# A change to a kernel

A Trainium2 kernel in Tile for eight cores. Each change is traced through the code before it is run; then its result is given, and at the end why.

## The reference

~~~python
import numpy as np
import jax
import jax.numpy as jnp
def _softmax(x, axis=-1):
    return jax.nn.softmax(x, axis=axis)
def _gelu(x):
    return jax.nn.gelu(x, approximate=True)
def _silu(x):
    return jax.nn.silu(x)
def _sigmoid(x):
    return jax.nn.sigmoid(x)
def _layernorm(x, axis=-1, eps=1e-05):
    m = jnp.mean(x, axis=axis, keepdims=True)
    v = jnp.var(x, axis=axis, keepdims=True)
    return (x - m) / jnp.sqrt(v + eps)
def _scatter_add(tgt, idx, src, axis=0):
    return tgt.at[idx].add(src)
def _segment_sum(src, seg, n):
    return jax.ops.segment_sum(src, seg, n)
kernel_name = 'mk_adj_preln_d4_adj_r2_d4028e'
def setup_float32(seed: int=0):
    np.random.seed(seed)
    _w = jnp.asarray
    def _rec_inputs():
        import jax
        import jax.numpy as jnp
        _gk = jax.random.key(0)
        x = -0.0005207 + 1.001 * jax.random.normal(jax.random.fold_in(_gk, 1), (3327, 256), jnp.float32)
        _a = jax.random.bernoulli(jax.random.fold_in(_gk, 2), 0.00961827, (3327, 3327))
        _af = _a.astype(jnp.float32)
        adj = _af
        return (x, adj)
    x, adj = _rec_inputs()
    def _L0_gnn_setup():
        import jax, jax.numpy as jnp
        import numpy as np
        ALPHA = 0.2
        NEG_INF = -1000000000000.0
        key = jax.random.key(0)
        k1, k2, k3, k4, k5 = jax.random.split(key, 5)
        N, F = (2048, 256)
        inp = jax.random.normal(k1, (N, F), dtype=jnp.float32)
        adj = jax.random.randint(k2, (N, N), 0, 2).astype(jnp.float32)
        W = jax.random.normal(k3, (F, F), dtype=jnp.float32) * (1.414 / np.sqrt(F))
        a = jax.random.normal(k4, (2 * F, 1), dtype=jnp.float32) * 0.05
        wtrans = jax.random.normal(k5, (2 * F, F), dtype=jnp.float32) * (1.414 / np.sqrt(1.5 * F))
        return {'inp': inp, 'adj': adj, 'W': W, 'a': a, 'wtrans': wtrans}
    _L0_gnn_all = _L0_gnn_setup()
    _L0_gnn_in = {k: v for k, v in _L0_gnn_all.items() if k in ('W', 'a', 'wtrans')}
    del _L0_gnn_all
    def _L1_gnn_setup():
        import jax, jax.numpy as jnp
        import numpy as np
        N = 4096
        DIN = 256
        DOUT = 256
        key = jax.random.key(0)
        k1, k2, k3 = jax.random.split(key, 3)
        x = jax.random.normal(k1, (N, DIN), dtype=jnp.float32)
        adj = jax.random.uniform(k2, (N, N), dtype=jnp.float32)
        W = jax.random.normal(k3, (DIN, DOUT), dtype=jnp.float32) * (1.0 / np.sqrt(DIN))
        b = jnp.zeros((DOUT,), dtype=jnp.float32)
        return {'x': x, 'adj': adj, 'W': W, 'b': b}
    _L1_gnn_all = _L1_gnn_setup()
    _L1_gnn_in = {k: v for k, v in _L1_gnn_all.items() if k in ('W', 'b')}
    del _L1_gnn_all
    def _L2_gnn_setup():
        import jax, jax.numpy as jnp
        import numpy as np
        def _bin_sign(v):
            return jnp.sign(v)
        def _bin_sign_z(v):
            return jnp.maximum(jnp.sign(v), 0.0)
        key = jax.random.key(0)
        k1, k2, k3 = jax.random.split(key, 3)
        N, D_IN, D_OUT = (4096, 256, 256)
        x = jax.random.normal(k1, (N, D_IN), dtype=jnp.float32)
        support = jax.random.uniform(k2, (N, N), dtype=jnp.float32)
        weight = jax.random.normal(k3, (D_OUT, D_IN), dtype=jnp.float32)
        return {'x': x, 'support': support, 'weight': weight}
    _L2_gnn_all = _L2_gnn_setup()
    _L2_gnn_in = {k: v for k, v in _L2_gnn_all.items() if k in ('weight',)}
    del _L2_gnn_all
    def _L3_gnn_setup():
        import jax, jax.numpy as jnp
        import numpy as np
        N = 5000
        IN_F = 256
        OUT_F = 256
        key = jax.random.key(0)
        k1, k2, k3 = jax.random.split(key, 3)
        x = jax.random.normal(k1, (N, IN_F), dtype=jnp.float32)
        adj = jax.random.uniform(k2, (N, N), dtype=jnp.float32)
        stdv = 1.0 / np.sqrt(OUT_F)
        weight = jax.random.uniform(k3, (IN_F, OUT_F), dtype=jnp.float32, minval=-stdv, maxval=stdv)
        t = jnp.ones((1,), dtype=jnp.float32)
        return {'x': x, 'adj': adj, 't': t, 'weight': weight}
    _L3_gnn_all = _L3_gnn_setup()
    _L3_gnn_in = {k: v for k, v in _L3_gnn_all.items() if k in ('t', 'weight')}
    del _L3_gnn_all
    return {'x': x, 'adj': adj, 'L0_gnn_W': _L0_gnn_in['W'], 'L0_gnn_a': _L0_gnn_in['a'], 'L0_gnn_wtrans': _L0_gnn_in['wtrans'], 'L1_gnn_W': _L1_gnn_in['W'], 'L1_gnn_b': _L1_gnn_in['b'], 'L2_gnn_weight': _L2_gnn_in['weight'], 'L3_gnn_t': _L3_gnn_in['t'], 'L3_gnn_weight': _L3_gnn_in['weight']}
def reference_float32(x, adj, L0_gnn_W, L0_gnn_a, L0_gnn_wtrans, L1_gnn_W, L1_gnn_b, L2_gnn_weight, L3_gnn_t, L3_gnn_weight):
    import jax
    import jax.numpy as jnp
    def _L0_gnn_ref(inp, adj, W, a, wtrans):
        import jax, jax.numpy as jnp
        import numpy as np
        ALPHA = 0.2
        NEG_INF = -1000000000000.0
        F_out = W.shape[1]
        h = inp @ W
        Wh1 = h @ a[:F_out, :]
        Wh2 = h @ a[F_out:, :]
        e = jax.nn.leaky_relu(Wh1 + Wh2.T, ALPHA)
        mask = adj > 0
        attention = jax.nn.softmax(jnp.where(mask, e, NEG_INF), axis=1)
        negative_attention = -jax.nn.softmax(jnp.where(mask, -e, NEG_INF), axis=1)
        h_prime = attention @ inp
        h_prime_negative = negative_attention @ inp
        h_prime_double = jnp.concatenate([h_prime, h_prime_negative], axis=1)
        new_h_prime = h_prime_double @ wtrans
        return jax.nn.elu(new_h_prime)
    def _L1_gnn_ref(x, adj, W, b):
        import jax, jax.numpy as jnp
        import numpy as np
        N = 4096
        DIN = 256
        DOUT = 256
        rowsum = adj.sum(axis=1)
        d_inv_sqrt = jnp.where(rowsum > 0, rowsum ** (-0.5), 0.0)
        normalized_adj = d_inv_sqrt[:, None] * adj * d_inv_sqrt[None, :]
        support = normalized_adj @ x
        out = support @ W + b
        return jax.nn.relu(out)
    def _L2_gnn_ref(x, support, weight):
        import jax, jax.numpy as jnp
        import numpy as np
        def _bin_sign(v):
            return jnp.sign(v)
        def _bin_sign_z(v):
            return jnp.maximum(jnp.sign(v), 0.0)
        bw = _bin_sign(weight)
        ba = _bin_sign_z(x)
        xw = ba @ bw.T
        out = support @ xw
        return jax.nn.relu(out)
    def _L3_gnn_ref(x, adj, t, weight):
        import jax, jax.numpy as jnp
        import numpy as np
        N = 5000
        IN_F = 256
        OUT_F = 256
        ts = t[0]
        support = x @ weight
        return (1.0 - ts) * support + ts * (adj @ support)
    h = jnp.maximum(_layernorm(x, axis=-1), 0.0)
    x = x + _L0_gnn_ref(h, adj, L0_gnn_W, L0_gnn_a, L0_gnn_wtrans)
    h = jnp.maximum(_layernorm(x, axis=-1), 0.0)
    x = x + _L1_gnn_ref(h, adj, L1_gnn_W, L1_gnn_b)
    h = jnp.maximum(_layernorm(x, axis=-1), 0.0)
    x = x + _L2_gnn_ref(h, adj, L2_gnn_weight)
    h = jnp.maximum(_layernorm(x, axis=-1), 0.0)
    x = x + _L3_gnn_ref(h, adj, L3_gnn_t, L3_gnn_weight)
    return x
_drawn_inputs = setup_float32
def setup_float32(seed=0):
    import zlib
    import numpy as np
    out = dict(_drawn_inputs(seed))
    spreads = {'L1_gnn_b': (0.0, 0.1)}
    factors = {}
    for name, (base, spread) in spreads.items():
        noise = np.random.default_rng([zlib.crc32(name.encode()), seed]).standard_normal(out[name].shape)
        drawn = base * np.exp(spread * noise) if base else spread * noise
        out[name] = jnp.asarray(drawn.astype(out[name].dtype))
    for name, factor in factors.items():
        out[name] = (out[name] * factor).astype(out[name].dtype)
    return out
def setup_inputs():
    return {k: jnp.asarray(v).astype(jnp.bfloat16) for k, v in setup_float32(0).items()}
def reference(**inputs):
    out = reference_float32(**{k: v.astype(jnp.float32) for k, v in inputs.items()})
    return jax.tree.map(lambda v: v.astype(jnp.bfloat16), out)
~~~

## The kernel

This version passes the check below.

~~~python
from contextlib import ExitStack
from concourse import bass, mybir
from concourse.masks import make_identity
ALU = mybir.AluOpType
ACT = mybir.ActivationFunctionType
AX = mybir.AxisListType
BF = mybir.dt.bfloat16
F32 = mybir.dt.float32
I32 = mybir.dt.int32
N = 3327
D = 256
OWN = 416
NT = 4
SZ = [112, 112, 96, 96]
OFF = [0, 112, 224, 320]
KN = [7, 7, 6, 6]
K0 = [0, 7, 14, 20]
NK = 26
TAIL = 12
SH = 2
RING = 6
PW = 416 + SH
EPS = 1e-5
GROUPS = [list(range(8))]
def input_shard_spec():
    return {}
def kernel(tc, ins, outs):
    nc = tc.nc
    x, adj, out = ins["x"], ins["adj"], outs[0]
    with (
        tc.sbuf_pool(name="sb", bufs=1) as sb,
        tc.sbuf_pool(name="wk", bufs=2) as wk,
        tc.psum_pool(name="ps", bufs=1) as ps,
    ):
        def acc_tile(t, shape, dt, nm):
            return ps.tile(shape, dt, name=nm, tag=f"acc{t}")
        def z_tile(shape, dt, nm):
            return ps.tile(shape, dt, name=nm, tag="z", bufs=2)
        def m_tile(shape, dt, nm):
            return ps.tile(shape, dt, name=nm, tag="m", bufs=2)
        def load_rows(eng, pid, dst, src, f, t):
            body = bass.AP(src, 0, [[NK * f, 128], [f, NK - 1], [1, f]])
            kn = KN[t] - (t == 3)
            rows = body[bass.ds(pid * 16, 16), K0[t]:K0[t] + kn, :].rearrange("p a f -> a p f")
            eng.dma_start(out=dst[0:16 * kn, t, 0:f], in_=rows)
            if t == 3:
                tail = bass.AP(src, (NK - 1) * f, [[NK * f, 127], [1, f]])
                last = (pid * OWN + (OWN - 1)) % N
                eng.dma_start(out=dst[80:95, t, 0:f], in_=tail[bass.ds(pid * 16, 15), :])
                eng.dma_start(out=dst[95:96, t, 0:f], in_=src[bass.ds(last, 1), :])
        front = ExitStack()
        front.enter_context(tc.manual_schedule())
        W0 = sb.tile([128, 2, D], BF, name="W0")
        abc = sb.tile([128, 2, D], BF, name="abc")
        xin = sb.tile([128, NT, D], BF, name="xin")
        A = sb.tile([128, NT, 3328], BF, name="A")
        idf = sb.tile([128, 128], F32, name="idf")
        idb = sb.tile([128, 128], BF, name="idb")
        epst = sb.tile([128, 1], F32, name="epst")
        m1t = sb.tile([128, 1], F32, name="m1t")
        onesW = sb.tile([128, 34], BF, name="onesW")
        onesA, onesR = onesW[:, 2:34], onesW[:, 0:32]
        U2B = sb.tile([128, NK, 32], BF, name="U2B")
        sel = sb.tile([128, 3], F32, name="sel")
        mv = sb.tile([128, NT, 2], F32, name="mv")
        wh1 = sb.tile([128, NT], F32, name="wh1")
        T = sb.tile([128, NK, OWN], BF, name="T")
        PM = sb.tile([128, 2 * NK + RING, PW], BF, name="PM")
        MP, MM = PM[:, 0:NK], PM[:, NK:2 * NK]
        PX = sb.tile([128, NK + RING, OWN], BF, name="PX")
        rxA = sb.tile([128, NK, D + 2], BF, name="rxA")
        rxB = sb.tile([128, NK, D], BF, name="rxB")
        hM = sb.tile([128, NK, D], BF, name="hM")
        warm = hM[:, 0:2, :].rearrange("p k f -> p (k f)")
        nc.vector.memset(warm, 0.0)
        nc.gpsimd.memset(A[:, :, N:N + 1], 0.0)
        nc.scalar.dma_start(out=W0[:], in_=ins["L0_gnn_W"][:, :].rearrange("(b p) f -> p b f", p=128))
        nc.scalar.dma_start(out=abc[:], in_=ins["L0_gnn_a"][:, :].rearrange("(w f) o -> (o w) f", w=2).partition_broadcast(128))
        pid_s = nc.sync.partition_id()
        pid_a = nc.scalar.partition_id()
        pid_g = nc.gpsimd.partition_id()
        load_rows(nc.sync, pid_s, A, adj, N, 0)
        load_rows(nc.scalar, pid_a, xin, x, D, 1)
        load_rows(nc.sync, pid_s, xin, x, D, 0)
        load_rows(nc.sync, pid_s, xin, x, D, 2)
        load_rows(nc.gpsimd, pid_g, xin, x, D, 3)
        for t in range(1, NT):
            load_rows(nc.sync, pid_s, A, adj, N, t)
        nc.scalar.preload_act_table_set("natural_log_exp_and_others")
        def keep_warm(n):
            w = z_tile([128, 512], F32, "warmup")
            for _ in range(n):
                nc.tensor.matmul(w[:], lhsT=warm[:, 0:128], rhs=warm, start=True, stop=True)
        keep_warm(8)
        make_identity(nc, idf[:])
        nc.vector.memset(epst[:], EPS)
        nc.vector.memset(m1t[:], -1.0)
        nc.vector.memset(onesW[:], 0.0)
        nc.vector.memset(onesW[:, 2:3], 1.0)
        nc.vector.memset(mv[:], 1.0)
        nc.gpsimd.memset(wh1[:], 0.0)
        nc.gpsimd.memset(U2B[:], 0.0)
        nc.gpsimd.memset(MP[:, :, 0:1], 1.0)
        nc.gpsimd.memset(MP[:, :, 1:2], 0.0)
        nc.gpsimd.affine_select(out=MP[:, NK - 1, 0:1], in_=MP[:, NK - 1, 0:1], compare_op=ALU.is_ge, fill=0.0, base=126, pattern=[[0, 1]], channel_multiplier=-1)
        class Exchange:
            def __init__(self, dst, w):
                self.dst, self.w = dst, w
                self.es = ExitStack()
                self.cc = self.es.enter_context(tc.collective(replica_groups=GROUPS, shared_outs=[dst[:]], sems=NT))
                self.inc = [0] * NT
            def view(self, t):
                return self.dst[:, K0[t]:K0[t] + KN[t], 0:self.w]
            def send(self, t, src):
                self.inc[t] = self.cc.remote_dma_broadcast_einops(
                    self.view(t), src[:SZ[t], 0:self.w], remote_sem=self.cc.sems[t],
                    repeat="R (a p) f -> S (R p) a f", sizes={"p": 16})
            def finish(self):
                for t in range(NT):
                    self.cc.wait_inc(self.cc.sems[t], self.inc[t], acquire=[self.view(t)])
                self.es.close()
        def cols(t):
            return slice(SH + OFF[t], SH + OFF[t] + SZ[t])
        trs = {}
        def transposes(t, tj, tag):
            s = SZ[t]
            At = A[:s, t, :].rearrange("i (P k) -> i k P", k=NK)
            alloc = {"z": z_tile, "m": m_tile}.get(tag) or (lambda *a: acc_tile(tag, *a))
            pt = alloc([128, KN[tj], s], BF, f"tr{t}_{tj}")
            for a in range(KN[tj]):
                nc.tensor.matmul(pt[:, a, :], lhsT=At[:, K0[tj] + a, :], rhs=idb[:s, :s], is_transpose=True, start=True, stop=True)
            trs[t, tj] = pt
        def evac(t, tj, act=False):
            dst = T[:, K0[tj]:K0[tj] + KN[tj], OFF[t]:OFF[t] + SZ[t]]
            if act:
                nc.scalar.copy(dst, trs[t, tj][:])
            else:
                nc.vector.tensor_copy(dst, trs[t, tj][:])
        def mask(t, tj, eng=None):
            ks = slice(K0[tj], K0[tj] + KN[tj])
            (eng or nc.vector).tensor_scalar(out=MP[:, ks, cols(t)], in0=T[:, ks, OFF[t]:OFF[t] + SZ[t]], scalar1=0.0, scalar2=None, op0=ALU.is_gt)
        def strip_sum(pd, c, first, final, ones, src):
            nc.tensor.matmul(pd[32 * c:32 * c + 32, :], lhsT=ones, rhs=src, start=first, stop=final, tile_position=(0, 32 * c), skip_group_check=True)
        def stat(t):
            st = wk.tile([128, 6], F32, name="st")
            nc.vector.bn_stats(out=st[:SZ[t]], in_=xin[:SZ[t], t, :])
            nc.vector.bn_aggr(out=mv[:SZ[t], t, :], in_=st[:SZ[t]])
        lnv = sb.tile([128, NT], F32, name="lnv")
        rstd = sb.tile([128, NT], F32, name="rstd")
        nmr = sb.tile([128, NT], F32, name="nmr")
        mine0 = sb.tile([128, NT, D + 2], BF, name="mine0")
        own2 = sb.tile([128, NT], F32, name="own2")
        wab = sb.tile([128, 2, D], F32, name="wab")
        def inv_std(p):
            nc.scalar.activation(out=lnv[:, p], in_=mv[:, p, 1], func=ACT.Ln, bias=epst[:])
            nc.scalar.activation(out=rstd[:, p], in_=lnv[:, p], func=ACT.Exp, scale=-0.5)
        def shift(p):
            nc.vector.scalar_tensor_tensor(out=nmr[:, p], in0=mv[:, p, 0], scalar=-1.0, in1=rstd[:, p], op0=ALU.mult, op1=ALU.mult)
        def h0(t):
            s = SZ[t]
            nc.scalar.activation(out=mine0[:s, t, 0:D], in_=xin[:s, t, :], func=ACT.Relu, scale=rstd[:s, t:t + 1], bias=nmr[:s, t:t + 1])
        def dot(t, w, out):
            s = SZ[t]
            junk = wk.tile([128, D], F32, name="junk")
            nc.vector.tensor_tensor_reduce(out=junk[:s], in0=mine0[:s, t, 0:D], in1=wab[:s, w, :], scale=1.0, scalar=0.0, op0=ALU.mult, op1=ALU.add, accum_out=out[:s, t:t + 1])
        def split(p, s):
            hi, lo = mine0[:s, p, D], mine0[:s, p, D + 1]
            nc.vector.tensor_copy(hi, own2[:s, p])
            nc.vector.tensor_tensor(out=lo, in0=own2[:s, p], in1=hi, op=ALU.subtract)
        LO, HI = slice(0, 2), slice(2, 4)
        ex = Exchange(rxA, D + 2)
        wac = sb.tile([128, 2, 2], F32, name="wac")
        for b in range(2):
            for w in range(2):
                junk = wk.tile([128, D], F32, name="junk")
                nc.vector.tensor_tensor_reduce(out=junk[:], in0=W0[:, b, :], in1=abc[:, w, :], scale=1.0, scalar=0.0, op0=ALU.mult, op1=ALU.add, accum_out=wac[:, b, w:w + 1])
        nc.vector.tensor_copy(idb[:], idf[:])
        for w in range(2):
            pw = m_tile([128, D], F32, "pw")
            for b in range(2):
                nc.tensor.matmul(pw[:, b * 128:(b + 1) * 128], lhsT=wac[:, b, w:w + 1].to_broadcast([128, 128]), rhs=idf[:], start=True, stop=True)
            nc.scalar.copy(wab[:, w, :], pw[:])
        wacb = sb.tile([128, 2, 2], BF, name="wacb")
        nc.vector.tensor_copy(wacb[:], wac[:])
        for tj in range(4):
            transposes(0, tj, tj)
        def norms():
            for w in range(2):
                for b in range(2):
                    wcol = wacb[:, b, w:w + 1]
                    nc.tensor.matmul(pn[:, w:w + 1], lhsT=wcol.to_broadcast([128, 128]), rhs=wcol, start=(w == 0 and b == 0), stop=(b == 1), skip_group_check=True)
        pn = m_tile([128, 2], F32, "pn")
        nrm = sb.tile([128, 2], F32, name="nrm")
        lim = sb.tile([128, 1], F32, name="lim")
        fast = sb.tile([128, 1], F32, name="fast")
        sc = sb.tile([128, 1], F32, name="sc")
        fl = sb.tile([1, 1], I32, name="fl")
        xr = sb.tile([128, NT, D], F32, name="xr")
        norms()
        evac(0, 0, True)
        stat(0), stat(1)
        inv_std(LO)
        stat(2)
        shift(LO)
        h0(0), h0(1)
        stat(3)
        inv_std(HI)
        transposes(1, 0, "z")
        transposes(1, 1, "z")
        transposes(1, 2, 0)
        dot(0, 1, own2)
        shift(HI)
        h0(2), h0(3)
        dot(1, 1, own2)
        split(LO, 112)
        mask(0, 0, nc.gpsimd)
        ex.send(0, mine0[:, 0])
        ex.send(1, mine0[:, 1])
        for tj in range(1, 4):
            evac(0, tj, True)
        transposes(1, 3, 1)
        dot(2, 1, own2)
        nc.vector.tensor_copy(nrm[:], pn[:])
        dot(3, 1, own2)
        split(HI, 96)
        ex.send(2, mine0[:, 2])
        ex.send(3, mine0[:, 3])
        nc.vector.scalar_tensor_tensor(out=lim[:], in0=nrm[:, 0:1], scalar=0.64, in1=nrm[:, 1:2], op0=ALU.mult, op1=ALU.add)
        dot(0, 0, wh1)
        nc.vector.tensor_scalar(out=fast[:], in0=lim[:], scalar1=9.4, scalar2=None, op0=ALU.is_le)
        dot(1, 0, wh1)
        nc.vector.tensor_scalar(out=fl[:], in0=fast[0:1], scalar1=0.5, scalar2=None, op0=ALU.is_lt)
        nc.gpsimd.tensor_scalar(out=sc[:], in0=fast[:], scalar1=-0.2, scalar2=None, op0=ALU.mult)
        mask(0, 1, nc.gpsimd)
        dot(2, 0, wh1)
        dot(3, 0, wh1)
        transposes(2, 0, 2)
        transposes(2, 1, 3)
        evac(1, 0)
        evac(1, 2, True), evac(1, 3, True)
        ex.finish()
        w1bc = sb.tile([128, OWN], F32, name="w1bc")
        rho = sb.tile([128, OWN], BF, name="rho")
        pb = m_tile([128, OWN], F32, "pb")
        for t in range(NT):
            s = SZ[t]
            nc.tensor.matmul(pb[:, OFF[t]:OFF[t] + s], lhsT=wh1[:s, t:t + 1].to_broadcast([s, 128]), rhs=idf[:s, :s], start=True, stop=True)
        evac(1, 1)
        mask(1, 0)
        mask(0, 2, nc.gpsimd)
        evac(2, 1, True)
        evac(2, 0)
        transposes(3, 0, "m")
        flag = nc.values_load(fl[0:1, 0:1], min_val=0, max_val=1)
        nc.scalar.copy(w1bc[:], pb[:])
        mask(2, 0)
        transposes(3, 1, "z")
        transposes(2, 2, "z")
        evac(3, 0)
        nc.scalar.activation(out=rho[:], in_=w1bc[:], func=ACT.Exp, scale=0.8)
        nc.vector.tensor_reduce(out=sel[:], in_=idf[:].rearrange("p (c m) -> p m c", m=32)[:, 0:3, :], axis=AX.X, op=ALU.add)
        mask(3, 0)
        Wt = sb.tile([128, 4, D], BF, name="Wt")
        with tc.If(flag > 0):
            Ef = rxB[:].rearrange("p k f -> p (k f)").bitcast(F32)
            Xf = hM[:].rearrange("p k f -> p (k f)").bitcast(F32)
            X = Xf.rearrange("p (P k) -> p P k", k=NK)
            E3 = Ef.rearrange("p (k P) -> p k P", k=NK)
            wh2s = sb.tile([128, NK], F32, name="wh2s")
            ext = sb.tile([128, 2, NT], F32, name="ext")
            top = sb.tile([128, 2, NT], F32, name="top")
            nc.vector.tensor_tensor(out=wh2s[:], in0=rxA[:, :, D], in1=rxA[:, :, D + 1], op=ALU.add)
            nc.vector.tensor_tensor(out=E3, in0=idf[:].unsqueeze(1).to_broadcast([128, NK, 128]), in1=wh2s[:].unsqueeze(2).to_broadcast([128, NK, 128]), op=ALU.mult)
            for k in range(0, NK, 4):
                n = min(4, NK - k)
                pz = acc_tile(k // 4 % 2, [128, 4, 128], F32, "pz")
                nc.tensor.matmul(pz[:, 0:n, :].rearrange("p k P -> p (k P)"), lhsT=m1t[:].to_broadcast([128, 128]), rhs=Ef[:, 128 * k:128 * (k + n)], start=True, stop=True)
                nc.scalar.activation(out=X[:, :, k:k + n].rearrange("p P k -> p k P"), in_=pz[:, 0:n, :], func=ACT.Copy, scale=-1.0)
            nc.vector.memset(ext[:], 0.0)
            for t in range(NT):
                s = SZ[t]
                for w in range(2):
                    nc.vector.tensor_scalar(out=Ef[:s], in0=A[:s, t, :], scalar1=0.0, scalar2=1.0, op0=ALU.is_gt, op1=ALU.subtract)
                    nc.vector.scalar_tensor_tensor(out=Ef[:s], in0=Ef[:s], scalar=1e30, in1=Xf[:s], op0=ALU.mult, op1=(ALU.add, ALU.subtract)[w])
                    nc.vector.tensor_reduce(out=ext[:s, w, t:t + 1], in_=Ef[:s], axis=AX.X, op=ALU.max)
            for w in range(2):
                nc.vector.tensor_tensor(out=ext[:, w], in0=wh1[:], in1=ext[:, w], op=(ALU.add, ALU.subtract)[w])
                nc.vector.scalar_tensor_tensor(out=top[:, w], in0=ext[:, w], scalar=0.2, in1=ext[:, w], op0=ALU.mult, op1=ALU.max)
            pts = []
            for w in range(2):
                pt = acc_tile(2 + w, [128, OWN], F32, "pt")
                for t in range(NT):
                    s = SZ[t]
                    nc.tensor.matmul(pt[:, OFF[t]:OFF[t] + s], lhsT=top[:s, w, t:t + 1].to_broadcast([s, 128]), rhs=idf[:s, :s], start=True, stop=True)
                pts.append(pt)
            for k in range(0, NK, 8):
                n = min(8, NK - k)
                full = [128, n, OWN]
                Eg = Ef[:, 0:n * OWN].rearrange("p (k i) -> p k i", i=OWN)
                Xg = Xf[:, 0:n * OWN].rearrange("p (k i) -> p k i", i=OWN)
                nc.vector.tensor_tensor(out=Eg, in0=w1bc[:].unsqueeze(1).to_broadcast(full), in1=wh2s[:, k:k + n].unsqueeze(2).to_broadcast(full), op=ALU.add)
                nc.vector.scalar_tensor_tensor(out=Eg, in0=Eg, scalar=0.2, in1=Eg, op0=ALU.mult, op1=ALU.max)
                for w, dst in ((0, PX[:, k:k + n, :]), (1, MM[:, k:k + n, SH:])):
                    nc.vector.tensor_tensor(out=Xg, in0=Eg, in1=pts[w][:].unsqueeze(1).to_broadcast(full), op=ALU.subtract)
                    nc.vector.tensor_scalar(out=Xg, in0=Xg, scalar1=(1.0, -1.0)[w], scalar2=0.0, op0=ALU.mult, op1=ALU.min)
                    nc.scalar.activation(out=dst, in_=Xg, func=ACT.Exp)
        nc.sync.dma_start(out=Wt[:], in_=ins["L0_gnn_wtrans"][:, :].rearrange("(b p) f -> p b f", p=128))
        W1 = sb.tile([128, 2, D], BF, name="W1")
        nc.sync.dma_start(out=W1[:], in_=ins["L1_gnn_W"][:, :].rearrange("(b p) f -> p b f", p=128))
        W2r = sb.tile([128, 2, D], BF, name="W2r")
        nc.sync.dma_start(out=W2r[:], in_=ins["L2_gnn_weight"][:, :].rearrange("(b p) f -> p b f", p=128))
        W3 = sb.tile([128, 2, D], BF, name="W3")
        nc.sync.dma_start(out=W3[:], in_=ins["L3_gnn_weight"][:, :].rearrange("(b p) f -> p b f", p=128))
        b1 = sb.tile([128, D], BF, name="b1")
        nc.sync.dma_start(out=b1[:], in_=ins["L1_gnn_b"][:].unsqueeze(0).partition_broadcast(128))
        tsb = sb.tile([128, 1], BF, name="tsb")
        nc.sync.dma_start(out=tsb[:], in_=ins["L3_gnn_t"][:].unsqueeze(0).partition_broadcast(128))
        def spread(pd):
            ds = [wk.tile([128, 224], F32, name=f"ds{h}", bufs=1) for h in range(2)]
            nc.vector.tensor_copy(ds[0][:], pd[:, 0:224])
            nc.scalar.copy(ds[1][:, 0:192], pd[:, 224:OWN])
            return ds
        def to_columns(ds):
            pr = m_tile([128, NT, 3], F32, "pr")
            for t in range(NT):
                o = OFF[t] % 224
                nc.tensor.matmul(pr[:SZ[t], t, :], lhsT=ds[t // 2][:, o:o + SZ[t]], rhs=sel[:], start=True, stop=True)
            return pr
        def collect(pr, res):
            nc.vector.tensor_copy(res[:112, 0:2, :], pr[:112, 0:2, :])
            nc.vector.tensor_copy(res[:96, 2:4, :], pr[:96, 2:4, :])
        dsum = sb.tile([128, NT, 3], F32, name="dsum")
        dis = sb.tile([128, NT], F32, name="dis")
        lnd = sb.tile([128, NT], F32, name="lnd")
        neg = sb.tile([128, NT], F32, name="neg")
        rec = sb.tile([128, NT, 2], F32, name="rec")
        emp = sb.tile([128, NT], F32, name="emp")
        sg2 = sb.tile([128, 2, D], BF, name="sg2")
        W2 = sb.tile([128, 2, D], BF, name="W2")
        Wd = sb.tile([128, 2, D], BF, name="Wd")
        ts = sb.tile([128, 1], F32, name="ts")
        omt = sb.tile([128, 1], F32, name="omt")
        cb = sb.tile([128, D], BF, name="cb")
        nc.gpsimd.memset(dsum[:], 1.0)
        accs = [acc_tile(t, [128, 4, SZ[t] + (SH if t == 0 else 0)], F32, f"y{t}") for t in range(NT)]
        Y0 = [SH, 0, 0, 0]
        def att(k, t):
            s = SZ[t]
            for sg, P, h in ((0, MP, rxA), (1, MM, hM)):
                lo = 0 if (t == 0 and sg == 0) else Y0[t]
                for b in range(2):
                    nc.tensor.matmul(accs[t][:, 2 * sg + b, lo:Y0[t] + s], lhsT=h[:, k, b * 128:(b + 1) * 128], rhs=P[:, k, SH + OFF[t] - Y0[t] + lo:SH + OFF[t] + s], start=(k == 0 and b == 0 and sg == 0), stop=(k == NK - 1), skip_group_check=True)
        wh2 = sb.tile([128, NK], F32, name="wh2")
        nw2 = sb.tile([128, NK], F32, name="nw2")
        v1 = sb.tile([128, NK], F32, name="v1")
        v2 = sb.tile([128, NK], F32, name="v2")
        u2 = sb.tile([128, NK], F32, name="u2")
        def factors(ks):
            nc.vector.tensor_tensor(out=wh2[:, ks], in0=rxA[:, ks, D], in1=rxA[:, ks, D + 1], op=ALU.add)
            nc.scalar.activation(out=U2B[:, ks, 1], in_=wh2[:, ks], func=ACT.Exp, scale=sc[:])
            nc.scalar.activation(out=v1[:, ks], in_=wh2[:, ks], func=ACT.Exp)
            nc.scalar.activation(out=v2[:, ks], in_=wh2[:, ks], func=ACT.Exp, scale=0.2)
            nc.vector.tensor_scalar(out=nw2[:, ks], in0=wh2[:, ks], scalar1=-0.8, scalar2=None, op0=ALU.mult)
            nc.vector.tensor_copy(u2[:, ks], U2B[:, ks, 1])
        def scores(k0):
            for d in range(2):
                k = k0 + d
                nc.scalar.activation(out=PM[:, 2 * NK + k % RING, SH:], in_=w1bc[:], func=ACT.Exp, scale=-0.8, bias=nw2[:, k:k + 1])
                if k % 3 == 2 and k > 6:
                    nc.scalar.activation(out=hM[:, k, :], in_=rxA[:, k, 0:D], func=ACT.Copy, scale=u2[:, k:k + 1])
                else:
                    nc.gpsimd.tensor_scalar(out=hM[:, k, :], in0=rxA[:, k, 0:D], scalar1=u2[:, k:k + 1], scalar2=None, op0=ALU.mult)
        def positive(k):
            nc.vector.tensor_scalar(out=PX[:, NK + k % RING, :], in0=rho[:], scalar1=v1[:, k:k + 1], scalar2=v2[:, k:k + 1], op0=ALU.mult, op1=ALU.max)
        def row_sums(k0):
            for d in range(2):
                strip_sum(pdd, d, k0 == 0, k0 == NK - 2, onesA, MP[:, k0 + d, SH:])
            for d in range(2):
                strip_sum(pdd, 2 + d, k0 == 0, k0 == NK - 2, U2B[:, k0 + d, :], MM[:, k0 + d, SH:])
        def degrees(ks):
            for k in ks:
                strip_sum(pdd, k % 4, False, False, onesR, T[:, k, :])
        factors(slice(0, 7))
        transposes(3, 2, "m")
        scores(0)
        positive(0), positive(1)
        mask(1, 1)
        evac(3, 1, True)
        transposes(2, 3, "z")
        late = {0: ((2, 1), (3, 1)), 6: ((1, 2),), 8: ((2, 2), (3, 2)), 10: ((0, 3),), 12: ((1, 3),), 14: ((2, 3), (3, 3))}
        back = {0: (2, 2), 2: (3, 2), 4: (2, 3), 6: (3, 3)}
        for k0 in range(0, NK, 2):
            kk, slot = slice(k0, k0 + 2), k0 % RING
            if k0 + 2 < NK:
                scores(k0 + 2)
                positive(k0 + 2), positive(k0 + 3)
            nc.vector.tensor_tensor(out=MM[:, kk, SH:], in0=PM[:, bass.ds(flag * (k0 - NK - slot) + (2 * NK + slot), 2), SH:], in1=MP[:, kk, SH:], op=ALU.min)
            nc.vector.tensor_tensor(out=MP[:, kk, SH:], in0=PX[:, bass.ds(flag * (k0 - NK - slot) + (NK + slot), 2), :], in1=MP[:, kk, SH:], op=ALU.mult)
            for t, tj in late.get(k0, ()):
                mask(t, tj)
            if k0 in back:
                evac(*back[k0], True)
            for k in (k0, k0 + 1):
                for t in range(NT if k0 < NK - TAIL else 2):
                    att(k, t)
            if k0 == 0:
                factors(slice(7, NK))
                transposes(3, 3, "z")
                pdd = m_tile([128, OWN], F32, "pdd")
            row_sums(k0)
            if k0 in (8, 10, 12, 14):
                degrees(range((k0 - 8) * 13 // 4, (k0 - 6) * 13 // 4))
            if k0 == 16:
                nc.scalar.mul(Wt[:, 2:4, :], Wt[:, 2:4, :], -1.0)
                nc.vector.tensor_tensor(out=Wd[:], in0=Wt[:, 0:2, :], in1=Wt[:, 2:4, :], op=ALU.add)
            if k0 == 18:
                nc.scalar.activation(out=sg2[:], in_=W2r[:], func=ACT.Sign)
            if k0 == 20:
                pw2 = z_tile([128, 2, D], BF, "pw2")
                for ob in range(2):
                    for db in range(2):
                        nc.tensor.matmul(pw2[:, db, ob * 128:(ob + 1) * 128], lhsT=sg2[:, ob, db * 128:(db + 1) * 128], rhs=idb[:], is_transpose=True, start=True, stop=True)
            if k0 == 22:
                nc.scalar.copy(W2[:], pw2[:])
        for t in range(NT):
            nc.gpsimd.tensor_scalar(out=xr[:SZ[t], t, :], in0=xin[:SZ[t], t, :], scalar1=1.0, scalar2=None, op0=ALU.subtract)
        nc.gpsimd.tensor_copy(ts[:], tsb[:])
        nc.gpsimd.tensor_scalar(out=omt[:], in0=ts[:], scalar1=-1.0, scalar2=1.0, op0=ALU.mult, op1=ALU.add)
        def stats(t):
            s = SZ[t]
            st = wk.tile([128, 6], F32, name="st")
            nc.vector.bn_stats(out=st[:s], in_=xr[:s, t, :])
            nc.vector.bn_aggr(out=mv[:s, t, :], in_=st[:s])
        def inv_norm(t, bias):
            s = SZ[t]
            lv = wk.tile([128, 2], F32, name="lv", bufs=4)
            nc.scalar.activation(out=lv[:s, 0:1], in_=mv[:s, t, 1:2], func=ACT.Ln, bias=epst[:s])
            kw = {} if bias is None else {"bias": bias}
            nc.scalar.activation(out=lv[:s, 1:2], in_=lv[:s, 0:1], func=ACT.Exp, scale=-0.5, **kw)
            return lv[:s, 1:2]
        def centre(t, eng):
            s = SZ[t]
            q = wk.tile([128, D], F32, name="q")
            eng.tensor_scalar(out=q[:s], in0=xr[:s, t, :], scalar1=mv[:s, t, 0:1], scalar2=0.0, op0=ALU.subtract, op1=ALU.max)
            return q
        def scale_to(t, q, r, dst):
            nc.vector.tensor_scalar(out=dst, in0=q[:SZ[t]], scalar1=r, scalar2=None, op0=ALU.mult)
        def outgoing(nm):
            return wk.tile([128, D], BF, name=nm, tag="mine", bufs=8)
        zs, yts, us, ezs, lvs, dgs, sts, qs = {}, {}, {}, {}, {}, {}, {}, {}
        def tail0(t, ks):
            for k in ks:
                att(k, t)
        def take0(t):
            s, y0 = SZ[t], Y0[t]
            yt = wk.tile([128, 4, 112], BF, name="yt")
            if t == 0:
                nc.scalar.copy(yt[:, 2:4, :s], accs[t][:, 2:4, y0:y0 + s])
                nc.vector.tensor_copy(yt[:, 0:2, :s], accs[t][:, 0:2, y0:y0 + s])
            else:
                nc.scalar.copy(yt[:, :, :s], accs[t][:, :, y0:y0 + s])
            yts[t] = yt
        def project0(t):
            s, yt = SZ[t], yts[t]
            z = z_tile([128, 2, D], F32, "z0")
            for sg in (1, 0):
                for b in range(2):
                    nc.tensor.matmul(z[:s, sg, :], lhsT=yt[:, 2 * sg + b, :s], rhs=Wt[:, 2 * sg + b, :], start=(b == 0 and sg == 1), stop=(b == 1 and sg == 1), skip_group_check=True)
            zs[t] = z
        def add_mean(t):
            s = SZ[t]
            nc.tensor.matmul(zs[t][:s, 0, :], lhsT=dgs[t][:s, :s], rhs=cb[:s, :], start=False, stop=True, skip_group_check=True)
        def shift0(t):
            s = SZ[t]
            u = wk.tile([128, D], F32, name="u", tag="u")
            nc.scalar.activation(out=u[:s], in_=zs[t][:s, 0, :], func=ACT.Identity, scale=rec[:s, t, 0:1], bias=1.0)
            us[t] = u
        def weigh0(t):
            s = SZ[t]
            nc.vector.scalar_tensor_tensor(out=us[t][:s], in0=zs[t][:s, 1, :], scalar=rec[:s, t, 1:2], in1=us[t][:s], op0=ALU.mult, op1=ALU.add)
        def exp0(t):
            s = SZ[t]
            ez = wk.tile([128, D], F32, name="ez")
            nc.scalar.activation(out=ez[:s], in_=us[t][:s], func=ACT.Exp, bias=m1t[:s])
            ezs[t] = ez
        def elu0(t):
            s, u = SZ[t], us[t]
            nc.vector.scalar_tensor_tensor(out=u[:s], in0=ezs[t][:s], scalar=1.0, in1=u[:s], op0=ALU.min, op1=ALU.max)
        def add0(t):
            s, u = SZ[t], us[t]
            nc.vector.tensor_tensor(out=xr[:s, t, :], in0=u[:s], in1=xr[:s, t, :], op=ALU.add)
        def bn0(t):
            sts[t] = wk.tile([128, 6], F32, name="st")
            nc.vector.bn_stats(out=sts[t][:SZ[t]], in_=xr[:SZ[t], t, :])
        def aggr0(t):
            s = SZ[t]
            nc.vector.bn_aggr(out=mv[:s, t, :], in_=sts[t][:s])
            lvs[t] = inv_norm(t, lnd[:s, t:t + 1])
            qs[t] = centre(t, nc.vector if t == 3 else nc.gpsimd)
        def final0(t):
            m = outgoing("mine1")
            scale_to(t, qs[t], lvs[t], m[:SZ[t], :])
            ex.send(t, m)
        ex = Exchange(rxB, D)
        ds = spread(pdd)
        hm = wk.tile([128, 2], BF, name="hm")
        nc.vector.tensor_scalar(out=hm[:], in0=accs[0][:, 0:2, 0], scalar1=1.0 / N, scalar2=None, op0=ALU.mult)
        take0(0)
        tail = [range(k, k + 4) for k in range(NK - TAIL, NK, 4)]
        tail0(2, tail[0][:2])
        prd = to_columns(ds)
        project0(0)
        collect(prd, dsum)
        nc.vector.tensor_scalar(out=emp[:], in0=dsum[:, :, 0], scalar1=0.0, scalar2=None, op0=ALU.is_equal)
        nc.vector.scalar_tensor_tensor(out=rec[:], in0=dsum[:, :, 0:2], scalar=0.0, in1=dsum[:, :, 0:2], op0=ALU.is_equal, op1=ALU.add)
        for t in range(NT):
            s = SZ[t]
            dgs[t] = wk.tile([128, 112], BF, name="dg", bufs=4)
            (nc.gpsimd if t else nc.vector).tensor_scalar(out=dgs[t][:s, :s], in0=idb[:s, :s], scalar1=emp[:s, t:t + 1], scalar2=None, op0=ALU.mult)
        nc.vector.reciprocal(rec[:], rec[:])
        pc = m_tile([128, D], F32, "pc")
        for b in range(2):
            nc.tensor.matmul(pc[:], lhsT=hm[:, b:b + 1].to_broadcast([128, 128]), rhs=Wd[:, b, :], start=(b == 0), stop=(b == 1))
        nc.scalar.copy(cb[:], pc[:])
        take0(1)
        tail0(2, tail[0][2:])
        add_mean(0)
        tail0(2, tail[1])
        project0(1)
        shift0(0)
        nc.vector.tensor_scalar(out=lnd[:], in0=dsum[:, :, 2], scalar1=1e-30, scalar2=None, op0=ALU.max)
        nc.vector.tensor_scalar(out=neg[:], in0=dsum[:, :, 2], scalar1=0.0, scalar2=-1e30, op0=ALU.is_le, op1=ALU.mult)
        weigh0(0)
        add_mean(1)
        tail0(2, tail[2])
        exp0(0)
        shift0(1)
        nc.scalar.activation(out=lnd[:], in_=lnd[:], func=ACT.Ln)
        elu0(0)
        weigh0(1)
        add0(0)
        take0(2)
        exp0(1)
        tail0(3, tail[0])
        project0(2)
        add_mean(2)
        tail0(3, tail[1])
        tail0(3, tail[2])
        bn0(0)
        nc.vector.scalar_tensor_tensor(out=lnd[:], in0=lnd[:], scalar=-0.5, in1=neg[:], op0=ALU.mult, op1=ALU.add)
        elu0(1)
        shift0(2)
        aggr0(0)
        add0(1)
        weigh0(2)
        exp0(2)
        bn0(1)
        take0(3)
        project0(3)
        add_mean(3)
        final0(0)
        elu0(2)
        shift0(3)
        aggr0(1)
        add0(2)
        weigh0(3)
        exp0(3)
        bn0(2)
        final0(1)
        elu0(3)
        aggr0(2)
        add0(3)
        bn0(3)
        final0(2)
        aggr0(3)
        final0(3)
        keep_warm(4)
        nc.scalar.activation(out=dis[:], in_=lnd[:], func=ACT.Exp)
        front.close()
        ex.finish()
        def layer(nm, rx, finish, extra=None):
            ac = [acc_tile(t, [128, 2, 112], F32, f"{nm}{t}") for t in range(NT)]
            seen = set()
            def passes(tj, ti):
                s = SZ[ti]
                for k in range(K0[tj], K0[tj] + KN[tj]):
                    for b in range(2):
                        nc.tensor.matmul(ac[ti][:, b, :s], lhsT=rx[:, k, b * 128:(b + 1) * 128], rhs=T[:, k, OFF[ti]:OFF[ti] + s], start=(ti not in seen), stop=(k == K0[3] + KN[3] - 1), skip_group_check=True)
                        seen.add(ti)
            for ti in range(NT):
                passes(0, ti)
            passes(1, 0), passes(1, 1), passes(2, 0), passes(3, 0)
            if extra:
                for t in range(NT):
                    extra(t)
            passes(2, 1)
            finish(0, ac)
            passes(3, 1)
            passes(1, 2)
            finish(1, ac)
            passes(2, 2), passes(3, 2)
            passes(1, 3)
            finish(2, ac)
            passes(2, 3), passes(3, 3)
            finish(3, ac)
        def project(t, ac, W, extra=None):
            s = SZ[t]
            yt = wk.tile([128, 4, 112], BF, name="yt")
            if extra is None:
                nc.scalar.copy(yt[:, 0, :s], ac[t][:, 0, :s])
                nc.vector.tensor_copy(yt[:, 1, :s], ac[t][:, 1, :s])
            else:
                nc.vector.scalar_tensor_tensor(out=yt[:, 0:2, :s], in0=ac[t][:, :, :s], scalar=ts[:], in1=extra, op0=ALU.mult, op1=ALU.add)
            z = z_tile([128, D], F32, "z")
            for b in range(2):
                nc.tensor.matmul(z[:s, :], lhsT=yt[:, b, :s], rhs=W[:, b, :], start=(b == 0), stop=(b == 1))
            return z
        ex1 = Exchange(rxA, D)
        def finish1(t, ac):
            s = SZ[t]
            z = project(t, ac, W1)
            zz = wk.tile([128, D], F32, name="zz", tag="u")
            nc.vector.scalar_tensor_tensor(out=zz[:s], in0=z[:s], scalar=dis[:s, t:t + 1], in1=b1[:s], op0=ALU.mult, op1=ALU.add)
            nc.vector.scalar_tensor_tensor(out=xr[:s, t, :], in0=zz[:s], scalar=0.0, in1=xr[:s, t, :], op0=ALU.max, op1=ALU.add)
            stats(t)
            m = outgoing("mine2")
            nc.vector.tensor_scalar(out=m[:s, :], in0=xr[:s, t, :], scalar1=mv[:s, t, 0:1], scalar2=None, op0=ALU.is_gt)
            ex1.send(t, m)
        layer("a1", rxB, finish1)
        ex1.finish()
        ex2 = Exchange(rxB, D)
        mine3 = []
        def finish2(t, ac):
            s = SZ[t]
            z = project(t, ac, W2)
            nc.vector.scalar_tensor_tensor(out=xr[:s, t, :], in0=z[:s], scalar=0.0, in1=xr[:s, t, :], op0=ALU.max, op1=ALU.add)
            stats(t)
            m = outgoing("mine3")
            r = inv_norm(t, None)
            scale_to(t, centre(t, nc.vector), r, m[:s, :])
            ex2.send(t, m)
            mine3.append(m)
        layer("a2", rxA, finish2)
        ex2.finish()
        hT = [None] * NT
        def own_part(t):
            s = SZ[t]
            ph = m_tile([128, 2, 112], BF, "ph")
            for b in range(2):
                nc.tensor.matmul(ph[:, b, :s], lhsT=mine3[t][:s, b * 128:(b + 1) * 128], rhs=idb[:s, :s], is_transpose=True, start=True, stop=True)
            hT[t] = sb.tile([128, 2, 112], BF, name=f"hT{t}")
            nc.scalar.activation(out=hT[t][:, :, :s], in_=ph[:, :, :s], func=ACT.Copy, scale=omt[:])
        ex3 = Exchange(rxA, D)
        def finish3(t, ac):
            s = SZ[t]
            z = project(t, ac, W3, hT[t][:, :, :s])
            m = outgoing("mine4")
            nc.vector.tensor_tensor(out=m[:s, :], in0=z[:s], in1=xr[:s, t, :], op=ALU.add)
            ex3.send(t, m)
        layer("a3", rxB, finish3, own_part)
        ex3.finish()
        body = bass.AP(out, 0, [[NK * D, 128], [D, NK - 1], [1, D]])
        for t in range(NT):
            kn = KN[t] - (t == 3)
            nc.sync.dma_start(out=body[:, K0[t]:K0[t] + kn, :], in_=rxA[:, K0[t]:K0[t] + kn, 0:D])
        tail = bass.AP(out, (NK - 1) * D, [[NK * D, 127], [1, D]])
        nc.sync.dma_start(out=tail, in_=rxA[:127, NK - 1, 0:D])
~~~

## The check

Each version is built for the chip and then run in the instruction-level simulator with its race detector on. The run must end, and the outputs must be finite and agree with the reference within bounds. A version can fail by a data race, a semaphore race, a deadlock, NaN or inf, wrong values, a read of memory that it has not written, or a refusal by the build. The simulator fills memory that was never written with NaN and refuses most reads of bytes that still belong to an earlier tile. Tile gives a tile its slot at its first write; tiles of one tag take their slots in the order in which the code first writes them, while other ready work may be reordered; a deadlock over slots is found when the kernel is built.

## Change 1, to the kernel above

~~~diff
--- before.py
+++ after.py
@@ -16,7 +16,7 @@
 KN = [7, 7, 6, 6]
 K0 = [0, 7, 14, 20]
 NK = 26
-TAIL = 12
+TAIL = 16
 SH = 2
 RING = 6
 PW = 416 + SH
~~~

### Trace

1. The diff has one hunk: `TAIL = 12` becomes `TAIL = 16`. The name occurs in `for t in range(NT if k0 < NK - TAIL else 2)` and in `tail = [range(k, k + 4) for k in range(NK - TAIL, NK, 4)]`. It touches the matmuls into the PSUM tiles `accs[2]` and `accs[3]` (tags acc2, acc3). No semaphore, shape or tag is altered.

2. The main loop is run by hand. `NK - TAIL` was 14 and is now 10.
   - At k0 = 0, the condition 0 < 10 holds, so `att(0, t)` and `att(1, t)` run for t = 0..3. The first, with `k == 0 and b == 0 and sg == 0`, sets start in each accumulator's bank.
   - At k0 = 8, 8 < 10 holds, so k = 8, 9 run for all four t.
   - At k0 = 10, only t = 0, 1 run, and so on up to k0 = 24 (k = 24, 25).
   - So after the loop accs[0] and accs[1] hold k = 0..25, while accs[2] and accs[3] hold k = 0..9. Sixteen k values remain for each of the last two.

3. The list is formed next. `range(10, 26, 4)` gives 10, 14, 18, 22, so `tail` is [10..13], [14..17], [18..21], [22..25], which is four ranges. Before it was 14, 18, 22: three ranges.

4. The consumers follow. For t = 2: `tail0(2, tail[0][:2])` gives 10, 11; `tail0(2, tail[0][2:])` gives 12, 13; `tail0(2, tail[1])` gives 14..17; `tail0(2, tail[2])` gives 18..21. Then comes `take0(2)`. For t = 3: `tail0(3, tail[0])`, `tail0(3, tail[1])`, `tail0(3, tail[2])` give 10..21, then `take0(3)`. Is `tail[3]` used anywhere, perhaps by a loop over `tail`? Every call indexes with the literals 0, 1 or 2; the later `tail = bass.AP(out, ...)` only rebinds the name. So k = 22..25 is never multiplied in for t = 2 and t = 3.

5. Do the missing trips leave PSUM unwritten, giving NaN? Trips k = 0..9 write all four column blocks of accs[2] and accs[3], and `take0` reads `[:, :, y0:y0+s]` with y0 = 0 and s = 96, all of it written. The reads are finite and belong to the live tile.

6. Is a group without a stop refused? `stop=(k == NK - 1)` is never reached for t = 2, 3. The calls carry `skip_group_check=True`, and the Trainium skill's PSUM page says that the last-matmul flag has no observable effect on the hardware. The data read is the partial sum over k = 0..21. Whether a builder check objects regardless is not in the printed lines.

7. Could the earlier hand-over expose an unready operand? `att(10, 2)` in the tail reads MP and MM of k = 10, produced by the `ALU.mult` and `ALU.min` steps at k0 = 10. Those write all 416 columns in one instruction, before the tail in program order. The masks for tj = 1 (k = 7..13), t = 2 and 3, come from `late[0]` and for tj = 2 from `late[8]`, again earlier. This closes, with Tile placing the semaphores.

8. Could slots or order deadlock? No tile is added, and `accs` are first written at k0 = 0 as before. PE gets 4·2·8 = 64 fewer matmuls in all, and no wait is left without its producer: `take0(2)` simply depends on the last matmul issued, k = 21. Nothing cyclic appears.

9. What is the effect on the numbers? The denominators come from `row_sums(k0)`, which runs for all k0 through 24 over all columns. So `rec` holds complete sums while the numerators of own rows 224..415 lack 4 of 26 source blocks. With nodes numbered P·26 + k, about 15% of each such row's neighbours are dropped. Both attention halves of 192 of 416 rows per core shrink by roughly that much.

10. Does anything later hide it? `weigh0` and `shift0` turn the shrunken sums straight into xr. With `wtrans` spread near 0.07 over 512 inputs of about 0.4, z shifts by about 0.1 where x has spread near 1. Layer 1 averages these rows into its neighbours. Then `ALU.is_gt` against the mean flips a few percent of the binary features, and layer 2 sums those over about 32 neighbours. A rough estimate is an error of several percent of the output's scale, far above bf16 rounding. The bounds themselves are not printed.

11. Weighing: the one certain fault, on every schedule, is the unconsumed `tail[3]`, which leaves finite but incomplete attention sums. No race, deadlock, NaN or illegal operand follows from the change. The forecast is wrong values; the remaining doubt is a loose bound, or a builder check on the unstopped group.

Verdict before the run: it gives wrong values (chance of passing: 7 in 100).

### Result

The version gave wrong values.

~~~text
AssertionError: relative error 3.982786e-02 > 2e-2
assert 0.039827862637394906 < 0.02
~~~

## Trying a fix

Step 4 found it: with `TAIL = 16` the list has four ranges, and no call takes `tail[3]`, k = 22..25, for t = 2 and 3. The 3.98e-02 against 2e-2 is those missing products. Each accumulator needs its fourth call before its `take0`.

~~~diff
--- before.py
+++ after.py
@@ -534,4 +534,5 @@
         add_mean(1)
         tail0(2, tail[2])
+        tail0(2, tail[3])
         exp0(0)
         shift0(1)
@@ -547,4 +548,5 @@
         tail0(3, tail[1])
         tail0(3, tail[2])
+        tail0(3, tail[3])
         bn0(0)
         nc.vector.scalar_tensor_tensor(out=lnd[:], in0=lnd[:], scalar=-0.5, in1=neg[:], op0=ALU.mult, op1=ALU.add)
~~~

Both accumulators again receive k = 0..25 once each: 0..9 in the loop and 10..25 in the tail, with k = 25 reaching the stop. The added calls stand before `take0(2)` and `take0(3)`, and `rxA`, `hM`, `MP` and `MM` still hold their blocks there. No tile, tag or send is added, so slots and semaphore counts stay as they were. A second fault hidden by the first seems unlikely. Chance of passing: 95 in 100.

The patched version passed the check.

The run confirms that the fourth range was all that the accumulators lacked; the patched version was not run on a chip. For t = 2 the call added for that range is its fifth, not its fourth, because `tail[0]` is split over two calls. The patch cures the fault: each accumulator for t = 2 and 3 gets every k once, and sixteen of them stay in the tail, as the change set out. Nothing is given up. The calls still name ranges by literal index, so another length of `tail` would need them mended again.

## Why change 1 failed

The rule comes from the code: every k must be accumulated once into each row tile's accumulator before its `take0`. At `TAIL = 12` the lines were protected because `tail` had exactly as many ranges as the literal indices name. The missing matmuls are absent from the program, so a chip would compute the same incomplete sums.

The trace in hindsight. The forecast was right, by the real cause. Step 4 decided it: it listed each `tail0` call and found `tail[3]` unused.

Step 8 is false in "4·2·8 = 64 fewer matmuls": one `att` issues four matmuls, 2 signs times 2 halves, so 4 k times 2 tiles times 4 is 32. Its finding of no deadlock does not depend on that.

Step 10 skips a stage in "straight into xr": `shift0` and `weigh0` write `us[t]`, which passes through `elu0` before `add0` writes `xr`; the error still reaches `xr`. Its "several percent" was a rough estimate that the message fits. The result settles both doubts of step 11: the bound was tight enough, and the builder did not refuse a group whose stop is never reached, which step 6 had left to unprinted lines.

To carry over. When a constant sets how many ranges a list holds, count the ranges and check that the hand-indexed consumers still use all of them. Here that means listing every k that each accumulator receives before it is read.
